# A change to a kernel

A Trainium2 kernel in raw Bass. Each change is traced through the code before it is run; then its result is given, and at the end why.

## The inputs

From the reference program:

~~~python
kernel_name = 'mk_decoder_preln_d4_seqx_r4_38baa7'
~~~

The reference program's inputs, by name, type and shape:

~~~text
x: float32 [16, 128, 256]
ctx_768: float32 [16, 128, 192]
L0_attn_Wq: float32 [256, 256]
L0_attn_bq: float32 [256]
L0_attn_Wk: float32 [256, 256]
L0_attn_bk: float32 [256]
L0_attn_Wv: float32 [256, 256]
L0_attn_bv: float32 [256]
L0_attn_Wo: float32 [256, 256]
L0_attn_bo: float32 [256]
L0_xattn_Wq: float32 [256, 256]
L0_xattn_bq: float32 [256]
L0_xattn_Wk: float32 [192, 256]
L0_xattn_bk: float32 [256]
L0_xattn_Wv: float32 [192, 256]
L0_xattn_bv: float32 [256]
L0_xattn_Wo: float32 [256, 256]
L0_xattn_bo: float32 [256]
L0_xattn_ln_gamma: float32 [256]
L0_xattn_ln_beta: float32 [256]
L0_ffn_Wr: float32 [256, 32]
L0_ffn_br: float32 [32]
L0_ffn_Wg_s: float32 [256, 128]
L0_ffn_bg_s: float32 [128]
L0_ffn_Wu_s: float32 [256, 128]
L0_ffn_bu_s: float32 [128]
L0_ffn_Wd_s: float32 [128, 256]
L0_ffn_bd_s: float32 [256]
L0_ffn_Wg: float32 [32, 256, 128]
L0_ffn_bg: float32 [32, 128]
L0_ffn_Wu: float32 [32, 256, 128]
L0_ffn_bu: float32 [32, 128]
L0_ffn_Wd: float32 [32, 128, 256]
L0_ffn_bd: float32 [32, 256]
L1_attn_W_q: float32 [256, 256]
L1_attn_W_k: float32 [256, 256]
L1_attn_W_v: float32 [256, 256]
L1_attn_W_o: float32 [256, 256]
L1_attn_centers: float32 [16, 64, 16]
L1_attn_log_scales: float32 [16, 64]
L1_attn_amplitudes: float32 [16, 64]
L1_xattn_Wq: float32 [256, 1024]
L1_xattn_Wk: float32 [192, 1024]
L1_xattn_Wv: float32 [192, 1024]
L1_xattn_Wo: float32 [1024, 256]
L1_xattn_bo: float32 [256]
L1_ffn_w_gate: float32 [1024, 256]
L1_ffn_w_up: float32 [1024, 256]
L1_ffn_w_down: float32 [256, 1024]
L2_attn_norm_w: float32 [256]
L2_attn_out_w_blk: float32 [256, 512]
L2_attn_out_b_blk: float32 [256]
L2_attn_f_in_w: float32 [1288, 256]
L2_attn_f_conv_w: float32 [768, 4]
L2_attn_f_conv_b: float32 [768]
L2_attn_f_dt_bias: float32 [8]
L2_attn_f_A_log: float32 [8]
L2_attn_f_D: float32 [8]
L2_attn_f_gnorm_w: float32 [512]
L2_attn_f_out_w: float32 [256, 512]
L2_attn_b_in_w: float32 [1288, 256]
L2_attn_b_conv_w: float32 [768, 4]
L2_attn_b_conv_b: float32 [768]
L2_attn_b_dt_bias: float32 [8]
L2_attn_b_A_log: float32 [8]
L2_attn_b_D: float32 [8]
L2_attn_b_gnorm_w: float32 [512]
L2_attn_b_out_w: float32 [256, 512]
L2_xattn_Wq: float32 [256, 512]
L2_xattn_Wk: float32 [192, 512]
L2_xattn_Wv: float32 [192, 512]
L2_xattn_Wout: float32 [512, 256]
L2_xattn_bout: float32 [256]
L2_ffn_Wg: float32 [256, 8]
L2_ffn_W1: float32 [8, 256, 512]
L2_ffn_W2: float32 [8, 512, 256]
L3_attn_proj_w: float32 [256, 256]
L3_attn_proj_b: float32 [256]
L3_attn_wq: float32 [16, 16, 16]
L3_attn_wk: float32 [16, 16, 16]
L3_xattn_Wq: float32 [256, 512]
L3_xattn_Wk: float32 [192, 512]
L3_xattn_Wv: float32 [192, 512]
L3_xattn_Wo: float32 [512, 256]
L3_xattn_bo: float32 [256]
L3_ffn_W_fc: float32 [1024, 256]
L3_ffn_b_fc: float32 [1024]
L3_ffn_A_fc: float32 [16, 256]
L3_ffn_B_fc: float32 [1024, 16]
L3_ffn_W_proj: float32 [256, 1024]
L3_ffn_b_proj: float32 [256]
L3_ffn_A_proj: float32 [16, 1024]
L3_ffn_B_proj: float32 [256, 16]
~~~

## The kernel

This version passes the check below. Parts that the changes do not touch are left out, as marked.

~~~python
from contextlib import ExitStack, contextmanager
import itertools
from itertools import count
import numpy as np
import concourse.bass as bass
from concourse import mybir
F32 = mybir.dt.float32
BF16 = mybir.dt.bfloat16
F32R = mybir.dt.float32r
I32 = mybir.dt.int32
ALU = mybir.AluOpType
ACT = mybir.ActivationFunctionType
AX = mybir.AxisListType
P = 128
# ... lines 15 to 19 left out
GT = GROUP * SEQ
TOKENS = BATCH * SEQ
PAD = 32
# ... lines 23 to 26 left out
def sl(i, n=P):
    return slice(i * n, (i + 1) * n)
# ... lines 29 to 32 left out
        self.side, self.coming, self.issued, self.mine = "left", [], [0, 0], 1
# ... lines 34 to 93 left out
        self.engine, self.sem, self.count = engine, sem, 0
# ... lines 95 to 99 left out
    part = Part("load", "loaded")
# ... lines 101 to 118 left out
    part = Part("land", "late")
# ... lines 120 to 131 left out
def gemm_part(k, title, jobs, banks=range(8)):
# ... lines 133 to 135 left out
    for _, _, _, engine, _ in jobs:
        place.append((engine, counts[engine]))
        counts[engine] += 1
    part = Part(title, "product_ready act_took dve_took")
    def bank(n):
        rows, columns = jobs[n][:2]
        return k.ps[0:rows, banks[n % B], 0:columns]
# ... lines 143 to 181 left out
        for i, block in enumerate(blocks):
# ... lines 183 to 203 left out
def feature_jobs(dst, weights, source, rows, width, bias=None, n0=0):
    jobs = []
# ... lines 206 to 210 left out
def token_pairs(k, source, rows, j, weights, columns, bias=None):
# ... lines 212 to 215 left out
def residual_jobs(k, g, source, tiles, weights, bias=None):
    jobs = []
# ... lines 218 to 225 left out
        last = nc.vector.bn_stats(k.stats[:, j, :], source(j))
    link(last)
    for j in range(GROUP):
        last = nc.vector.bn_aggr(k.moments[:, j, :], k.stats[:, j, :])
# ... lines 230 to 237 left out
    part = Part("norm", "step measured rooted normed turned")
# ... lines 239 to 278 left out
def sb(k, stack, name, shape, dtype=F32):
    k.names += 1
    return stack.enter_context(k.nc.sbuf_tensor(f"{name}_{k.names}", shape, dtype, side=k.side))
# ... lines 282 to 284 left out
    k.side = {"left": "right", "right": "left"}[mine]
    yield
    k.side = mine
# ... lines 288 to 306 left out
def l0_attn(k):
    nc = k.nc
    n = "L0_attn_"
    HEADS = 4
    with ExitStack() as stack:
# ... lines 312 to 318 left out
        side = sb(k, stack, "side", [P, 2])
# ... lines 320 to 329 left out
        minus_peak, total, share = (sb(k, stack, f"attn_{m}", [P, 2, 4, HEADS]) for m in ("minus_peak", "total", "share"))
# ... lines 331 to 358 left out
        mixed_bank, project_bank = k.ps[:, 7, 0:DIM], k.ps[:, 7, DIM:2 * DIM]
# ... lines 360 to 372 left out
        for s_ in slots:
            here = list(jobs_of(s_))
            g_, step_ = norm_of(s_)
# ... lines 376 to 388 left out
        with phase(k, "attention", names) as (block, s_):
# ... lines 390 to 399 left out
            def _(pe):
                def score(b, half):
# ... lines 402 to 462 left out
                for s in slots:
                    jobs = jobs_of(s)
                    coming, here, done = 0 <= s + 1 < BATCH, 0 <= s < BATCH, 0 <= s - 1 < BATCH
# ... lines 466 to 487 left out
            def _(dve):
# ... lines 489 to 513 left out
                def take(b):
                    dve.wait_ge(s_["mixed"], b + 1)
                    if b >= 2:
                        dve.wait_ge(s_["projected"], b - 1)
                    v_.tensor_copy(oT[:, b % 2, :, :].rearrange("p a t -> p (a t)"), mixed_bank).then_inc(s_["taken"], 1)
# ... lines 519 to 521 left out
                    v_.tensor_tensor(k.x[:, b, :], project_bank, k.x[:, b, :], ALU.add).then_inc(s_["added"], 1)
# ... lines 523 to 533 left out
                for s in slots:
                    jobs = jobs_of(s)
# ... lines 536 to 560 left out
            def _(act):
# ... lines 562 to 594 left out
                for s in slots:
                    jobs = jobs_of(s)
# ... lines 597 to 616 left out
                    nc.gpsimd.tensor_tensor(x, x, bo[:, :].unsqueeze(1).broadcast_to([P, GROUP, DIM]), ALU.add).then_inc(s_["biased"], 1)
# ... lines 618 to 631 left out
def cross_attention(k, layer, heads, wo_name, bo_name, kept=None, ternary_ahead=False):
    nc = k.nc
    W = heads * 64
    T = W // P
# ... lines 636 to 638 left out
    with ExitStack() as stack:
# ... lines 640 to 659 left out
        peak, total, share = (sb(k, stack, f"attn_{m}", [P, 2, 2, 4]) for m in ("peak", "total", "share"))
# ... lines 661 to 664 left out
        mixed_bank, query_bank, first_bank, second_bank = (k.ps[:, n, :] for n in (4, 5, 6, 7))
# ... lines 666 to 694 left out
        with phase(k, "cross", names) as (block, s_):
# ... lines 696 to 711 left out
            def _(pe):
                done = {"double": 0, "project": 0, "xturn": 0}
# ... lines 714 to 740 left out
                def score(n):
# ... lines 742 to 906 left out
                    v_.tensor_tensor(x, first_bank[:, 0:DIM], x, ALU.add).then_inc(s_["added"], 1)
# ... lines 908 to 934 left out
            def _(act):
# ... lines 936 to 958 left out
                def take(n):
                    act.wait_ge(s_["mixed"], n + 1)
                    if n >= 2:
                        act.wait_ge(s_["projected"], n - 1)
                    nc.scalar.activation(oT[:, n % 2, :, :], mixed_bank.rearrange("p (a t) -> p a t", a=4), ACT.Copy).then_inc(s_["taken"], 1)
# ... lines 964 to 1001 left out
                    nc.gpsimd.tensor_tensor(x, x, bo[:, :].unsqueeze(1).broadcast_to([P, GROUP, DIM]), ALU.add).then_inc(s_["biased"], 1)
# ... lines 1003 to 1017 left out
class Kept:
    JOBS = [(kind, g, i) for g in range(GROUPS) for kind in ("keys", "values") for i in range(2)]
# ... lines 1020 to 1022 left out
        self.k, self.layer, self.RING = k, layer, ring
# ... lines 1024 to 1040 left out
        job, part = divmod(number, 3)
# ... lines 1042 to 1056 left out
    def take(self, act, job, banks, staging):
        act.wait_ge(self.made, job + 1)
        if job >= self.RING:
            act.wait_ge(self.stored[job % self.RING], 16 * (job // self.RING))
        for n in range(2):
            last = self.k.nc.scalar.activation(staging[:, job % self.RING, n, :], banks[n], ACT.Copy)
        last.then_inc(self.took, 1)
# ... lines 1064 to 1080 left out
def l0_xattn(k):
    nc = k.nc
    n = "L0_xattn_"
    HEADS = 4
    LENGTHS, OUTER, INNER = slice(0, 2 * GROUP), slice(2 * GROUP, 3 * GROUP), slice(3 * GROUP, 4 * GROUP)
    with ExitStack() as stack:
# ... lines 1087 to 1092 left out
        side = sb(k, stack, "side", [P, 2])
# ... lines 1094 to 1110 left out
        minus_peak, total, share = (sb(k, stack, f"attn_{m}", [P, 2, 4, HEADS]) for m in ("minus_peak", "total", "share"))
# ... lines 1112 to 1115 left out
        mixed_bank, project_bank = k.ps[:, 7, 0:DIM], k.ps[:, 7, DIM:2 * DIM]
# ... lines 1117 to 1158 left out
        with phase(k, "attention", names) as (block, s_):
# ... lines 1160 to 1168 left out
            def _(pe):
                def score(b, half):
# ... lines 1171 to 1187 left out
                def make(job):
# ... lines 1189 to 1191 left out
                    if job_before(at) is not None:
                        by, done = taken_by[job_before(at)]
# ... lines 1194 to 1242 left out
                for s in slots:
                    first, second, late = jobs_of(s)
                    coming, here, done = 0 <= s + 1 < BATCH, 0 <= s < BATCH, 0 <= s - 1 < BATCH
# ... lines 1246 to 1274 left out
            def _(dve):
# ... lines 1276 to 1318 left out
                def take(b):
                    dve.wait_ge(s_["mixed"], b + 1)
                    if b >= 2:
                        dve.wait_ge(s_["projected"], b - 1)
                    v_.tensor_copy(oT[:, b % 2, :, :].rearrange("p a t -> p (a t)"), mixed_bank).then_inc(s_["taken"], 1)
# ... lines 1324 to 1490 left out
            def _(pool):
                g_ = nc.gpsimd
# ... lines 1493 to 1540 left out
def l0_ffn(k):
    nc = k.nc
    E, TOP, INNER = 32, 8, 128
# ... lines 1544 to 1546 left out
    FIRST = (0, 4, 12)
    CHUNKS = ((0,), (1, 2), (3,))
# ... lines 1549 to 1556 left out
    with ExitStack() as stack:
# ... lines 1558 to 1561 left out
        before = sb(k, stack, "before", [P, P])
# ... lines 1563 to 1589 left out
        share = sb(k, stack, "share", [P, FIRST[2], TOP])
# ... lines 1591 to 1613 left out
        JOBS = (("x", 0, 0), ("x", 0, 1), ("route", 0), ("x", 1, 0), ("x", 1, 1), ("x", 2, 0), ("x", 2, 1),
# ... lines 1615 to 1654 left out
        with phase(k, "experts", names) as (block, s), ExitStack() as more:
# ... lines 1656 to 1868 left out
            def _(dve):
# ... lines 1870 to 1902 left out
                def mark(g):
                    T = SIZES[g]
# ... lines 1905 to 1925 left out
                    v.tensor_tensor(chosen[:, 0:T, 0:E], chosen[:, 0:T, 0:E], total[:, 0:T].unsqueeze(2).broadcast_to([P, T, E]), ALU.mult).then_inc(s["weighed"], 1)
# ... lines 1927 to 1932 left out
                def rank(g):
                    T = SIZES[g]
# ... lines 1935 to 1975 left out
                def take(u):
                    dve.wait_ge(s["downed"], u + 1)
                    if is_tile(u):
                        if u >= 4:
                            dve.wait_ge(s[f"wrote{u % 4}"], 16 * (u // 4))
                        v.tensor_copy(tile_out[:, u % 4, :], out_bank(u)).then_inc(s["out_taken"], 1)
                    else:
                        t = u - ALL
                        v.tensor_tensor(k.x[:, t, :], out_bank(u), k.x[:, t, :], ALU.add).then_inc(s["out_taken"], 1)
# ... lines 1985 to 2036 left out
def l2_ffn(k):
    nc = k.nc
    n = "L2_ffn_"
    E, INNER, TOP = 8, 512, TOKENS // 8
    M = INNER // P
    COLS = KD * INNER + M * DIM
    TILES = BATCH + E - 1
    STEPS = 15
# ... lines 2045 to 2047 left out
    with ExitStack() as stack:
# ... lines 2049 to 2051 left out
        same, earlier, before, inner, order = (sb(k, stack, m, [P, P]) for m in ("same", "earlier", "before", "inner", "order"))
# ... lines 2053 to 2069 left out
        index, share = k.place_back, k.share_back
# ... lines 2071 to 2107 left out
        with phase(k, "route", names) as (block, s), ExitStack() as more:
# ... lines 2109 to 2111 left out
            def _(sp):
# ... lines 2113 to 2115 left out
                for i in range(TILES + 4):
                    if i < TILES:
# ... lines 2118 to 2121 left out
                        sp.dma_start(tile_in[:, i % 4, :], rows_dram[sl(i), :]).then_inc(s[f"read{i % 4}"], 16)
# ... lines 2123 to 2135 left out
            def _(pe):
# ... lines 2137 to 2181 left out
                def turn(i):
                    pe.wait_ge(s[f"read{i % 4}"], 16 * (i // 4 + 1))
# ... lines 2184 to 2246 left out
            def _(dve):
# ... lines 2248 to 2256 left out
                v.reciprocal(rstd[:, :], rstd[:, :]).then_inc(s["measured"], 1)
# ... lines 2258 to 2320 left out
                def take(i):
                    dve.wait_ge(s["downed"], i + 1)
                    if i >= 4:
                        dve.wait_ge(k.wrote[i % 4], 16 * (i // 4))
                    v.tensor_copy(tile_out[:, i % 4, :], down_bank(i)).then_inc(s["taken"], 1)
# ... lines 2326 to 2337 left out
def l3_ffn(k):
    nc = k.nc
    INNER, RANK = 1024, 16
    M = INNER // P
    COPIES = 6
    DEEP = COPIES * RANK
    UP, SENSE, TURN = (0, 1, 2), 3, (6, 7)
    TURNS, SENSES = (2, 9, 19), (5, 14, 21)
    STEPS, LAG, RING, BLOCKS = GROUPS * M, 18, 4, 19
    n = "L3_ffn_"
    with ExitStack() as stack:
# ... lines 2349 to 2370 left out
        def ended_at(at):
            g, m = divmod(at - LAG, M)
            return g if m == M - 1 and 0 <= g < GROUPS else None
# ... lines 2374 to 2377 left out
        with phase(k, "feed", names) as (block, s):
            @block.sync
            def _(sp):
                fetch_next(k, sp)
                for g in range(GROUPS):
                    for half in range(KD):
                        sp.wait_ge(s["added"], KD * g + half + 1)
# ... lines 2385 to 2387 left out
            def _(pe):
# ... lines 2389 to 2453 left out
                def back(g, half):
# ... lines 2455 to 2458 left out
                    else:
                        pe.wait_ge(s["added"], KD * (g - 1) + half + 1)
# ... lines 2461 to 2491 left out
            def _(dve):
# ... lines 2493 to 2511 left out
                def measure(part):
# ... lines 2513 to 2521 left out
                    v.reciprocal(rstd[:, these], rstd[:, these]).then_inc(s["measured"], 1)
# ... lines 2523 to 2552 left out
                def add(g, half):
                    dve.wait_ge(s["backed"], KD * g + half + 1)
                    x = k.x[:, sl(g, GROUP), sl(half)]
                    v.tensor_tensor(x, k.ps[:, TURN[half], :].rearrange("p (j c) -> p j c", j=GROUP), x, ALU.add).then_inc(s["added"], 1)
# ... lines 2557 to 2587 left out
            def _(act):
# ... lines 2589 to 2592 left out
                def high_x(g):
                    act.wait_ge(s["xturned"], g + 1)
                    nc.scalar.activation(x_parts[g % 2][0][:, :, :].rearrange("p k t -> p (k t)"),
                                         k.ps[:, TURN[0]:TURN[1] + 1, :].rearrange("p k t -> p (k t)"), ACT.Copy).then_inc(s["high"], 1)
# ... lines 2597 to 2599 left out
                def gelu(at):
                    g, m = divmod(at, M)
                    act.wait_ge(s["up_made"], at + 1)
                    if at >= RING:
                        act.wait_ge(s["h_low"], at - RING + 1)
# ... lines 2605 to 2607 left out
                    nc.scalar.activation(h[:, at % RING, :], bank, ACT.Gelu, bias=bf[:, m:m + 1], scale=size[:, 0, 1:2]).then_inc(s["gelu_done"], 1)
                    nc.scalar.activation(h_parts[0][:, at % BLOCKS, :], bank, ACT.Gelu, bias=bf[:, m:m + 1],
                                         scale=size[:, 0, 1:2]).then_inc(s["gelu_done"], 1)
                def take(g, half):
                    act.wait_ge(s["downed"], M * (g + 1))
                    if g >= 1:
                        act.wait_ge(s["backed"], KD * (g - 1) + half + 1)
                    nc.scalar.activation(oT[:, half, :], out_bank(g, half), ACT.Identity, bias=bp[:, half:half + 1]).then_inc(s["taken"], 1)
# ... lines 2616 to 2638 left out
            def _(pool):
                link = Link(pool, s["readied"])
                g_ = nc.gpsimd
# ... lines 2642 to 2652 left out
def l1_attn(k):
    nc = k.nc
    H, D, C = 16, 16, 64
    PAIRS, T, R = H // 2, 2, 4
    VW, PW = D + 1, 2 * D
    n = "L1_attn_"
    yield []
    with ExitStack() as stack:
# ... lines 2661 to 2674 left out
        pooled, sums = sb(k, stack, "pooled", [P, GROUP, PAIRS, PW]), sb(k, stack, "sums", [P, GROUP, PAIRS, PW])
        share, oT = sb(k, stack, "share", [P, T, GT]), sb(k, stack, "oT", [P, T, GT])
        TOP, LAST = 8, BATCH - GROUP
# ... lines 2678 to 2706 left out
        JOBS = [w for g in SLOTS for w in slot_work(g) if w[0] != "round"]
# ... lines 2708 to 2712 left out
        def bank(job):
            if job[:2] == ("project", GROUPS - 1):
                return k.ps[:, job[2], :]
            return k.ps[:, 4 + JOBS.index(job) % 4, :]
        names = "tables wq_in wk_in wv_in wo_in squared_centers summed exped_scales prepared cleared measured rooted normed squared made act_took dve_took rounds exped capped step combined halved"
        with phase(k, "affinity", names) as (block, s):
# ... lines 2719 to 2733 left out
            def _(pe):
                def sum_squares():
# ... lines 2736 to 2741 left out
                    last.then_inc(s["summed"], 1)
# ... lines 2743 to 2836 left out
            def _(act):
                def raise_round(work):
# ... lines 2839 to 2842 left out
                    for b in range(R):
                        p = R * t + b
                        if kind == "k":
                            done = nc.scalar.activation(near_k[:, p, :], k.ps[:, b, :], ACT.Exp)
                        else:
                            done = nc.scalar.activation(near_q[:, p, :], k.ps[:, b, :], ACT.Exp, bias=shift[:, p:p + 1], scale=scales[:, p:p + 1])
                        done.then_inc(s["exped"], 1)
                def take(job):
                    kind, g, i = job
                    job_made(act, job)
                    if kind == "x":
                        nc.scalar.activation(xT[:, i, :], bank(job), ACT.Copy).then_inc(s["act_took"], 1)
                    elif kind == "pool":
                        if i >= 2:
                            job_made(act, ("turn", g, i - 2))
                        elif g:
                            job_made(act, ("turn", g - 1, i + 2))
                        nc.scalar.activation(gathered[:, i % 2, :], bank(job)[:, 0:2 * P], ACT.Copy).then_inc(s["act_took"], 1)
                    else:
                        nc.scalar.activation((qT if kind == "q" else kT)[g % 2][:, i, :], bank(job), ACT.Copy).then_inc(s["act_took"], 1)
# ... lines 2863 to 2883 left out
            def _(dve):
                v = nc.vector
                link = Link(dve, s["step"])
                def prepare():
# ... lines 2888 to 2904 left out
                    dve.wait_ge(s["summed"], 1)
# ... lines 2906 to 2928 left out
                def measure(g):
# ... lines 2930 to 2938 left out
                    v.reciprocal(k.rstd[:, :], k.rstd[:, :]).then_inc(s["measured"], 1)
# ... lines 2940 to 2946 left out
                def take(job):
                    kind, g, i = job
                    job_made(dve, job)
                    source = bank(job)
                    if kind == "v":
                        last = v.tensor_copy(values[g % 2][:, i, 0:H * VW].rearrange("p (h d) -> p h d", d=VW)[:, :, 0:D],
                                             source[:, 0:DIM].rearrange("p (h d) -> p h d", d=D))
                    elif kind == "project":
                        last = v.tensor_tensor(row(g, i), source[:, 0:DIM], row(g, i), ALU.add)
                    elif kind == "turn":
                        for side in range(2):
                            rows = sl(side, C)
                            found = source[rows, 0:2 * P].rearrange("p (a d) -> p a d", d=PAD)
                            by = amplitude[rows, :].unsqueeze(2).broadcast_to([C, PAIRS, D])
                            v.tensor_tensor(pooled[rows, i, :, sl(side, D)], found[:, :, 0:D], by, ALU.mult)
                            last = v.tensor_tensor(sums[rows, i, :, sl(side, D)], found[:, :, D:VW].broadcast_to([C, PAIRS, D]), by, ALU.mult)
                    elif kind == "sum":
                        last = v.tensor_scalar(share[:, i, :], source, 1e-6, None, ALU.add)
                    else:
                        link(v.reciprocal(share[:, i, :], share[:, i, :]))
                        last = v.tensor_tensor(oT[:, i, :], source, share[:, i, :], ALU.mult)
                    last.then_inc(s["dve_took"], 1)
                    if kind == "sum":
                        job_taken(dve, job)
# ... lines 2971 to 2982 left out
                def mix_in_halves():
                    g = GROUPS - 1
                    read = sum("dve" in takers(j) for j in JOBS[:JOBS.index(("sum", g, 0))])
                    for t in range(T):
                        job_made(dve, ("sum", g, t))
                        v.tensor_scalar(share[:, t, :], bank(("sum", g, t)), 1e-6, None, ALU.add).then_inc(s["dve_took"], 1)
                    dve.wait_ge(s["dve_took"], read + T)
                    job_made(dve, ("mix", g, T - 1))
                    for half in range(2):
                        columns = sl(half, GT // 2)
# ... lines 2993 to 3021 left out
            def _(pool):
# ... lines 3023 to 3025 left out
                nc.gpsimd.memset(sums[:, :, :, :], 0.0).then_inc(s["cleared"], 1)
# ... lines 3027 to 3037 left out
def l1_ffn(k):
    nc = k.nc
    INNER = 1024
    M = INNER // P
    CHUNK = 512
# ... lines 3043 to 3046 left out
    with ExitStack() as stack:
# ... lines 3048 to 3076 left out
        def jobs_of(slot):
            if slot < 0:
                return [("x", 0)]
            jobs = [("x", slot + 1)] if slot + 1 < GROUPS else []
# ... lines 3081 to 3085 left out
        JOBS = [job for slot in range(-1, GROUPS + 1) for job in jobs_of(slot)]
        TAKER = {"x": "act", "hidden": "act", "spread": "dve", "down": "dve"}
        def bank(job):
            return k.ps[:, 6 + JOBS.index(job) % 2, :]
# ... lines 3090 to 3095 left out
        with phase(k, "ternary", names) as (block, s):
# ... lines 3097 to 3191 left out
            def _(act):
# ... lines 3193 to 3195 left out
                def add_up(i, landed_, summed):
                    act.wait_ge(landed_, 16)
                    nc.scalar.activation(junk, flat[i], ACT.Abs, accum_out=size[:, i, 0:1]).then_inc(summed, 1)
                def take(job):
                    job_made(act, job)
                    source = bank(job).bitcast(BF16).rearrange("p (m t) -> p m t", m=2)
                    if job[0] == "x":
                        nc.scalar.activation(xTb[job[1] % 2][:, :, :], source, ACT.Copy).then_inc(s["act_took"], 1)
                    else:
                        _, g, i = job
                        if i == 0 and g >= 1:
                            job_made(act, ("down", g - 1, GROUP // 2 - 1))
                        nc.scalar.activation(hiddenT[:, 2 * i:2 * i + 2, :], source, ACT.Copy).then_inc(s["act_took"], 1)
# ... lines 3209 to 3230 left out
            def _(dve):
# ... lines 3232 to 3241 left out
                def measure(g):
# ... lines 3243 to 3249 left out
                    v.reciprocal(k.rstd[:, :], k.rstd[:, :]).then_inc(s["measured"], 1)
# ... lines 3251 to 3327 left out
def l2_attn(k):
    nc = k.nc
    INNER, STATE, HEADS, WIDTH, TAPS = 512, 128, 8, 64, 4
    M, CH = INNER // P, (INNER + 2 * STATE) // P
    COLS = 2 * INNER + 2 * STATE + HEADS
    JOBS = CH + M
# ... lines 3334 to 3336 left out
    FIRST = 6
    n = "L2_attn_"
    ways = "fb"
    with ExitStack() as stack:
# ... lines 3341 to 3354 left out
        with ExitStack() as inner:
# ... lines 3356 to 3376 left out
            def _(dve, s):
# ... lines 3378 to 3388 left out
                v.reciprocal(roots[:, 1, :], roots[:, 1, :]).then_inc(s["measured"], 1)
# ... lines 3390 to 3453 left out
        with phase(k, "scan", names) as (block, s):
# ... lines 3455 to 3459 left out
            def _(pe):
# ... lines 3461 to 3476 left out
                def sum_decays(g):
# ... lines 3478 to 3481 left out
                    last.then_inc(s["summed"], 1)
# ... lines 3483 to 3536 left out
                def spread(u, h):
# ... lines 3538 to 3547 left out
                    nc.tensor.matmul(k.ps[:, h % 2, :].rearrange("p (j t) -> p j t", j=GROUP), ident[:, :],
                                     masked[d][:, :].unsqueeze(1).broadcast_to([P, GROUP, P]), start=False, stop=True).then_inc(s["spread"], 1)
# ... lines 3550 to 3691 left out
            def _(pool):
                g_ = nc.gpsimd
                for u in range(-2, UNITS + 1):
                    if is_unit(u):
                        for h in range(HEADS):
# ... lines 3697 to 3699 left out
                            g_.tensor_tensor(lasting[:, h, :, :], lasting[:, h, :, :], pairs[:, :, :], ALU.mult).then_inc(s["weighted"], 1)
                    g = norm_in(u)
                    if g is not None:
# ... lines 3703 to 3707 left out
                        for j in range(GROUP):
                            last = g_.tensor_tensor(k.x[:, GROUP * g + j, :], k.x[:, GROUP * g + j, :], out_b[:, :], ALU.add)
                        last.then_inc(s["biased"], 1)
                    if is_unit(u):
                        for m in range(M):
                            pool.wait_ge(s["skipped"], M * u + m + 1)
                            pool.wait_ge(s["gated"], M * u + m + 1)
                            g_.tensor_tensor(y[u % 2][:, m, :], y[u % 2][:, m, :], gate[u % 2][:, m, :], ALU.mult).then_inc(s["multiplied"], 1)
# ... lines 3716 to 3720 left out
                            g_.tensor_tensor(squares[:, min(m, 1), :], y[u % 2][:, m, :], y[u % 2][:, m, :], ALU.mult).then_inc(s["squared"], 1)
                            if m >= 1:
                                pool.wait_ge(s["squared"], SQUARINGS * u + 2 * m)
                                g_.tensor_tensor(squares[:, 0, :], squares[:, 0, :], squares[:, 1, :], ALU.add).then_inc(s["squared"], 1)
            @block.vector
            def _(dve):
                v = nc.vector
                link = Link(dve, s["step"])
                def take_inputs(u, j):
# ... lines 3730 to 3733 left out
                    v.tensor_tensor(inputs[:, j, :].rearrange("p (h d) -> p h d", d=WIDTH), bank,
                                    dt[:, u % 2, j, :].unsqueeze(2).broadcast_to([P, HEADS, WIDTH]), ALU.mult).then_inc(s["took_inputs"], 1)
# ... lines 3736 to 3748 left out
                def measure(g):
# ... lines 3750 to 3757 left out
                    link(v.reciprocal(roots[:, 0, :], roots[:, 0, :]))
                    link(v.tensor_tensor(roots[:, 1, :], k.moments[:, :, 1], roots[:, 0, :], ALU.mult))
                    link(v.tensor_scalar(roots[:, 1, :], roots[:, 1, :], LN_EPS, None, ALU.add))
                    v.reciprocal(roots[:, 1, :], roots[:, 1, :]).then_inc(s["measured"], 1)
                def norm(g):
                    need(dve, "rooted", g)
                    need(dve, "biased", g)
# ... lines 3765 to 3776 left out
                def take_raw(g):
                    dve.wait_ge(s["raw"], g + 1)
                    v.tensor_tensor(raw[:, :, :, :].rearrange("p d j h -> p j d h"),
                                    k.ps[:, 7, 0:64].rearrange("p (j d h) -> p j d h", j=GROUP, d=2),
                                    dt_bias[:, :].rearrange("p (d h) -> p d h", d=2).unsqueeze(1).broadcast_to([P, GROUP, 2, HEADS]),
# ... lines 3782 to 3784 left out
                def plus_one(g):
# ... lines 3786 to 3791 left out
                    link(v.reciprocal(all_of(late), all_of(late)))
                    v.tensor_tensor(all_of(late), all_of(late), all_of(e), ALU.mult)
                    link(v.tensor_tensor(all_of(miss), all_of(miss), all_of(e), ALU.mult))
                def decays(g):
# ... lines 3796 to 3799 left out
                    v.tensor_tensor(decay[:, :, :, :], dt[:, :, :, :], rate[:, :].rearrange("p (d h) -> p d h", d=2).unsqueeze(2)
                                    .broadcast_to([P, 2, GROUP, HEADS]), ALU.mult).then_inc(s["decayed"], 1)
                def split(g):
                    dve.wait_ge(s["summed"], g + 1)
# ... lines 3804 to 3813 left out
                def mean(u):
                    dve.wait_ge(s["square_sums"], u + 1)
                    need(dve, "added", GROUP * (u - 1))
                    at = 128 + GROUP * (u % 2)
                    link(v.tensor_scalar(scale[u % 2][:, :], k.ps[:, 7, at:at + GROUP], 1.0 / INNER, LN_EPS, ALU.mult, ALU.add))
                    v.reciprocal(scale[u % 2][:, :], scale[u % 2][:, :]).then_inc(s["meant"], 1)
                def skip(u, m):
                    dve.wait_ge(s["mixed"], M * u + m + 1)
                    v.scalar_tensor_tensor(y[u % 2][:, m, :], conved[u % 2][:, m, :], small[way(u), "D"][:, m:m + 1],
                                           k.ps[:, 5 + (9 * u + 5 + m) % 2, :], ALU.mult, ALU.add).then_inc(s["skipped"], 1)
                def add(u, j):
                    if j == 0:
                        dve.wait_ge(s["scaled"], u + 1)
                        dve.wait_ge(s["biased"], u // 2 + 1)
                    dve.wait_ge(s["left"], GROUP * u + j + 1)
                    x = k.x[:, GROUP * (u // 2) + j, :]
                    v.scalar_tensor_tensor(x, k.ps[:, j % 2, 0:DIM], scale[u % 2][:, j:j + 1], x, ALU.mult, ALU.add).then_inc(s["added"], 1)
# ... lines 3831 to 3861 left out
def l3_attn(k):
    nc = k.nc
    H, D = 16, 16
    QT = TOKENS // P
    PAIRS, TILE = H // 2, P // 2
    Q_PARTS, K_PARTS, PLACES = (0, 0, 1), (0, 1, 0), (0, D, 2 * D + 2)
    DEEP = 3 * D + 2
    VW = D + 1
    CHUNK = 512
    CHUNKS = TOKENS // CHUNK
# ... lines 3872 to 3874 left out
    with ExitStack() as stack:
# ... lines 3876 to 3882 left out
        values = sb(k, stack, "values", [P, QT, H, VW])
# ... lines 3884 to 3886 left out
        with ExitStack() as inner:
# ... lines 3888 to 3892 left out
            with phase(k, "split", names) as (block, s):
# ... lines 3894 to 4019 left out
                def _(pool):
                    for r in range(4):
                        pool.wait_ge(k.wrote[r], 16 * len(range(r, k.tiles_back, 4)))
                    for t in range(BATCH):
                        nc.gpsimd.indirect_dma_start(expert_rows[:, t, :], None, k.expert_back[:, :],
                                                     bass.IndirectOffsetOnAxis(k.place_back[:, t:t + 1], 0)).then_inc(k.gathered[2 + t // GROUP], 16)
                    for i in range(2):
                        for side in range(2):
                            row0 = TILE * side + 2 * D
# ... lines 4029 to 4034 stand in the diff
        attn = sb(k, stack, "attn", [P, RING, CHUNK])
        head_values = sb(k, stack, "head_values", [P, 2, 2, QT, PAD])
# ... lines 4037 to 4049 stand in the diff
            r = (n + LEAD) // SPAN - 1
            return r if (n + LEAD) % SPAN == i and 0 <= r < UNITS else None
        def ended_at(n, i):
            u = n // SPAN - 1
# ... lines 4054 to 4068 stand in the diff
            def _(sp):
                for pair in range(PAIRS):
                    if pair >= 2:
                        sp.wait_ge(s["scored"], CHUNKS * SPAN * (pair - 1))
                    for a in range(2):
                        for side, (dst, order) in enumerate(((queries[pair % 2], Q_PARTS), (keys[pair % 2], K_PARTS))):
                            for place, part in zip(PLACES, order):
                                row0, to = (side * 2 + part) * DIM + (2 * pair + a) * D, TILE * a + place
                                sp.dma_start(dst[to:to + D, :].bitcast(F32), parts_dram[row0:row0 + D, :]).then_inc(loaded[pair % 2], 16)
                        to = TILE * a + 2 * D
# ... lines 4079 to 4081 left out
            def _(pe):
                def slot_free(job):
                    if slot_of[job] >= SB:
                        pe.wait_ge(s["read"], slot_of[job] - SB + 1)
                    else:
                        pe.wait_ge(s["value_took"], QT // 2)
                def value(i):
                    if i >= SB:
                        pe.wait_ge(s["value_took"], i - SB + 1)
# ... lines 4091 to 4095 left out
                    last.then_inc(s["value_made"], 1)
                def score(n):
                    u, i = n // SPAN, n % SPAN
                    pair, c, kt, a = u // CHUNKS, u % CHUNKS, i // 2, i % 2
# ... lines 4100 to 4102 left out
                    slot_free(("score", n))
                    nc.tensor.matmul(bank(("score", n)), keys[pair % 2][rows, sl(kt)], queries[pair % 2][rows, sl(c, CHUNK)],
                                     start=True, stop=True).then_inc(s["scored"], 1)
                def probe(p):
                    pair, t, c, a = p // (CHUNKS * SPAN), p // 8 % QT, p // 2 % 4, p % 2
                    rows = slice(TILE * a, TILE * a + DEEP)
                    if p % (CHUNKS * SPAN) == 0:
                        pe.wait_ge(loaded[pair % 2], 16 * 14 * (pair // 2 + 1))
                    if p >= PB and p % 2 == 0:
                        pe.wait_ge(s["maxed"], (p - PB) // 2 + 1)
                    last = nc.tensor.matmul(k.ps[:, SB + p % PB, :], queries[pair % 2][rows, sl(t)], keys[pair % 2][rows, sl(c, CHUNK)],
                                            start=True, stop=True)
# ... lines 4115 to 4138 stand in the diff
                    value(i)
                for n in steps:
                    if n < 16 - LEAD and n % 4 == 0:
                        value(4 + (n + LEAD) // 4)
                    if n % 2 == 0:
                        for p in (n + LEAD, n + LEAD + 1):
                            if p < TOTAL:
                                probe(p)
                        if scored(n):
# ... lines 4148 to 4157 stand in the diff
                v.memset(head_values[:, :, :, :, :], 0.0).then_inc(s["cleared"], 1)
                def peak_of(p):
                    r, i, at = p // SPAN, p % SPAN // 2, SB + p % PB
                    if i == 0 and r >= 2:
                        dve.wait_ge(s["peaked"], r - 1)
                    dve.wait_ge(s["probed"], p // 2 + 1)
                    v.tensor_reduce(peaks[:, r % 2, i // CHUNKS, :, i % CHUNKS], k.ps[:, at:at + 2, :], AX.X, ALU.max).then_inc(s["maxed"], 1)
                def peak_of_all(r):
                    dve.wait_ge(s["maxed"], 16 * (r + 1))
                    if r >= 2:
                        dve.wait_ge(s["parted"], r - 1)
                    v.tensor_reduce(peak[:, r % 2, :, :], peaks[:, r % 2, :, :, :], AX.X, ALU.max, negate=True).then_inc(s["peaked"], 1)
                def turn_rows(r):
                    dve.wait_ge(s["parted"], r + 1)
                    if r >= 2:
                        dve.wait_ge(s["raised"], 8 * (r - 1))
# ... lines 4174 to 4181 stand in the diff
                        if p % 2:
                            peak_of(p - 1)
                        if p % SPAN == SPAN - 1:
                            peak_of_all(p // SPAN)
                    if row_at(n, TURN) is not None:
                        turn_rows(row_at(n, TURN))
                    if ended_at(n, DIVIDE) is not None:
                        divide(ended_at(n, DIVIDE))
            @block.scalar
            def _(act):
                def exp(n):
                    act.wait_ge(s["scored"], n + 1)
                    if n >= RING:
                        act.wait_ge(s["mixed"], (n - RING) // 4 + 1)
                    nc.scalar.activation(attn[:, n % RING, :], bank(("score", n)), ACT.Exp, scale=1.0 / 16.0).then_inc(s["read"], 1)
                def take_values(i):
                    act.wait_ge(s["value_made"], i + 1)
                    nc.scalar.activation(values[:, 2 * i:2 * i + 2, :, 0:D], k.ps[:, i % SB, :].rearrange("p (o h d) -> p o h d", o=2, d=D),
                                         ACT.Copy).then_inc(s["value_took"], 1)
                def out(u):
# ... lines 4202 to 4228 stand in the diff
                    if pair >= 2:
                        pool.wait_ge(s["mixed"], 8 * CHUNKS * (pair - 1))
                    g_.tensor_copy(head_values[:, pair % 2, :, :, 0:VW],
                                   values[:, :, sl(pair, 2), :].rearrange("p t a v -> p a t v")).then_inc(s["fetched"], 1)
                    done["fetched"] += 1
                def part(r):
                    pool.wait_ge(s["peaked"], r + 1)
# ... lines 4236 to 4238 left out
                    link(g_.tensor_copy(out[:, :, :, 0].bitcast(F32R), m))
                    g_.tensor_tensor(out[:, :, :, 1], m, out[:, :, :, 0], ALU.subtract).then_inc(s["parted"], 1)
                    done["parted"] += 1
                def lay_rows(r):
                    pair, c = r // CHUNKS, r % CHUNKS
                    pool.wait_ge(s["rows_turned"], r + 1)
                    pool.wait_ge(loaded[pair % 2], 16 * 14 * (pair // 2 + 1))
                    for name, count in done.items():
                        if count:
                            pool.wait_ge(s[name], count)
                    for a in range(2):
                        row0 = TILE * a + 2 * D
                        rows = queries[pair % 2][row0:row0 + 2, sl(c, CHUNK)].rearrange("p (b q t) -> p b q t", b=4, q=4)
# ... lines 4252 to 4272 stand in the diff
                    whole = values[:, 2 * i:2 * i + 2, :, 0:D]
                    g_.tensor_tensor(whole, whole, bp_all[:, :].rearrange("p (h d) -> p h d", d=D).unsqueeze(1).broadcast_to([P, 2, H, D]),
                                     ALU.add).then_inc(s["biased"], 1)
                landed(k, pool)
                for i in range(QT // 2):
                    add_bias(i)
                pool.wait_ge(s["biased"], QT // 2)
                link(g_.memset(peak_parts[:, :, :, :, :], 0.0))
                fetch(0)
                for n in steps:
                    if n + LEAD < TOTAL and (n + LEAD) % SPAN == SPAN - 1:
                        part((n + LEAD) // SPAN)
                    if row_at(n, RAISE) is not None:
# ... lines 4286 to 4293 stand in the diff
    n = "L0_xattn_"
    for m in "qkvo":
        w[n + "W" + m] = i[n + "W" + m]
    for m in ("bq", "bk", "bv", "bo", "ln_gamma", "ln_beta"):
        w[n + m] = np.repeat(row(i[n + m]), P, axis=0)
    n = "L0_ffn_"
    w[n + "Wr"], w[n + "br"] = i[n + "Wr"], row(i[n + "br"])
# ... lines 4301 to 4328 left out
    w[n + "b_fc"], w[n + "b_proj"] = columns(i[n + "b_fc"]), columns(i[n + "b_proj"])
# ... lines 4330 to 4339 left out
    for m in ("log_scales", "amplitudes"):
        w[n + m] = columns(i[n + m].reshape(-1))
# ... lines 4342 to 4345 left out
    w[n + "norm_w"], w[n + "out_b"] = columns(i[n + "norm_w"]), np.repeat(row(i[n + "out_b_blk"]), P, axis=0)
# ... lines 4347 to 4352 left out
    for number, d in enumerate("fb"):
# ... lines 4354 to 4356 left out
        w[m + "gnorm_w"], w[m + "conv_b"] = columns(i[m + "gnorm_w"]), columns(i[m + "conv_b"])
        w[m + "conv_w"] = i[m + "conv_w"].reshape(6, P, 4).transpose(1, 0, 2)
        w[m + "D"] = columns(np.repeat(i[m + "D"], 64))
# ... lines 4360 to 4362 left out
    w[n + "proj_b"], w[n + "proj_b_all"] = columns(i[n + "proj_b"]), np.repeat(row(i[n + "proj_b"]), P, axis=0)
# ... lines 4364 to 4383 left out
        k.side = ("left", "right")[i % 2]
# ... lines 4385 to 4398 left out
def build(nc, w, out):
    with ExitStack() as stack:
# ... lines 4401 to 4403 left out
        k.ps = stack.enter_context(nc.psum_tensor("ps", [P, 8, 512], F32))
# ... lines 4405 to 4410 left out
        k.scan = {m: stack.enter_context(nc.semaphore(f"scan_{m}")) for m in (
            "high_x low_x gate_read took_raw normed_x pool_step weighted mixed skipped multiplied squared square_sums meant scaled left added".split())}
# ... lines 4413 to 4429 left out
def pad_heads(a, axis):
    a = np.moveaxis(a, axis, -1)
    b = np.zeros(a.shape[:-1] + (16, PAD), a.dtype)
    b[..., :16] = a.reshape(a.shape[:-1] + (16, 16))
    return np.ascontiguousarray(np.moveaxis(b.reshape(a.shape[:-1] + (16 * PAD,)), -1, axis))
def columns(b):
# ... lines 4436 to 4444 left out
def lay_out(i):
# ... lines 4446 to 4453 left out
    w[n + "bq"], w[n + "bk"] = columns(i[n + "bq"]), columns(i[n + "bk"])
    for m in ("bv", "bo"):
        w[n + m] = np.repeat(row(i[n + m]), P, axis=0)
    w["side"] = np.tile(np.repeat(np.eye(2, dtype=np.float32), 16, axis=0), (4, 1))
# ... lines 4458 to 4474 left out
~~~

## The check

Each version is built for the chip and then run in the instruction-level simulator with its race detector on. The run must end, and the outputs must be finite and agree with the reference within bounds. A version can fail by a data race, a semaphore race, a deadlock, NaN or inf, wrong values, a read of memory that it has not written, or a refusal by the build. The simulator fills memory that was never written with NaN and refuses most reads of bytes that still belong to an earlier tile. The race detector takes semaphore waits and drains, with what follows from them, as order. Queue order serves between TensorE's matmuls and transposes, except in the row-tile case below; on another engine it does not order a compute instruction's write after an earlier compute instruction's read, whatever the distance. It also counts as data races, when nothing orders them, two engines on one PSUM bank and 32-partition quadrant, reads included; two matmuls from different row tiles of one tiling mode into one bank and quadrant; and two Pool instructions in which different Q7 cores both read or both write the same 16 partitions, the cores being counted from each operand's start partition. A wait on an engine's compute instruction covers its earlier compute instructions. Most reads of SBUF or PSUM bytes last written under another tensor's name are refused, padding included.

## Change 1, to the kernel above

~~~diff
--- before.py
+++ after.py
@@ -4029,6 +4029,7 @@
                             nc.gpsimd.memset(keys[i][row0:row0 + 2, :].bitcast(F32), 1.0).then_inc(s["lined"], 1)
                     pool.wait_ge(s["lined"], 4)
         RING, SPAN, LEAD = 16, 2 * QT, 48
+        HALF = CHUNK // 2
         SB, PB = 3, 4
         UNITS = PAIRS * CHUNKS
         TOTAL = UNITS * SPAN
@@ -4037,13 +4038,11 @@
         peaks = sb(k, stack, "peaks", [P, 2, 4, 2, CHUNKS])
         peak = sb(k, stack, "peak", [P, 2, 4, 2])
         peak_parts, peak_rows = (sb(k, stack, m, [P, 2, 4, 2, PAD]) for m in ("peak_parts", "peak_rows"))
-        output = sb(k, stack, "output", [P, CHUNK])
-        unturned = sb(k, stack, "unturned", [P, 4, 4, PAD])
-        sums, fresh = sb(k, stack, "sums", [P, 4, 2, VW]), sb(k, stack, "fresh", [P, 4, 2, D])
-        share = sb(k, stack, "share", [P, 4, 2])
-        mixed_bank = k.ps[:, 7, :]
+        output = sb(k, stack, "output", [P, HALF])
+        unturned, fresh = sb(k, stack, "unturned", [P, 2, 4, PAD]), sb(k, stack, "fresh", [P, 2, 4, D])
+        share = sb(k, stack, "share", [P, 2, 4])
         steps = range(-LEAD, TOTAL + SPAN)
-        OUT, UNTURN, SUM, DIVIDE, TURN, RAISE = 6, 15, 17, 24, 5, 8
+        OUT, UNTURN, DIVIDE, TURN, RAISE = 9, 15, 24, 5, 8
         def scored(n):
             return 0 <= n < TOTAL
         def row_at(n, i):
@@ -4054,15 +4053,17 @@
             return u if n % SPAN == i and 0 <= u < UNITS else None
         slot_of = {}
         for n_ in steps:
-            jobs = [("score", n_)] if scored(n_) else []
-            if ended_at(n_, UNTURN) is not None:
-                jobs.append(("unturn", ended_at(n_, UNTURN)))
+            jobs = [("unturn", ended_at(n_, UNTURN))] if ended_at(n_, UNTURN) is not None else []
+            if scored(n_):
+                jobs.append(("score", n_))
             for job in jobs:
                 slot_of[job] = len(slot_of)
         def bank(job):
             return k.ps[:, slot_of[job] % SB, :]
+        def mixed_bank(u):
+            return k.ps[:, 7, sl(u % 2, HALF)]
         names = ("loaded0 loaded1 pool_step cleared fetched probed maxed peaked parted rows_turned raised scored read mixed outed "
-                 "unturned summed shared added value_made value_took biased")
+                 "unturned shared added value_made value_took biased")
         with phase(k, "heads", names) as (block, s):
             loaded = [s[f"loaded{i}"] for i in range(2)]
             @block.sync
@@ -4115,24 +4116,23 @@
                     if p % 2:
                         last.then_inc(s["probed"], 1)
                 def mix(m, half):
-                    u, part = m // 8, m % 8
-                    columns = sl(half, CHUNK // 2)
-                    if half == 0:
-                        pe.wait_ge(s["read"], slot_of["score", 4 * m + 3] + 1)
-                    if part == 0 and half == 0:
+                    u, block = m // 8, 2 * (m % 8) + half
+                    pe.wait_ge(s["read"], slot_of["score", 4 * m + 2 * half + 1] + 1)
+                    if block == 0:
                         pe.wait_ge(s["fetched"], u // CHUNKS + 1)
-                        if u >= 1:
-                            pe.wait_ge(s["outed"], u)
+                        if u >= 2:
+                            pe.wait_ge(s["outed"], u - 1)
                     for strip in range(4):
-                        last = nc.tensor.matmul(mixed_bank[sl(strip, PAD), columns], head_values[:, u // CHUNKS % 2, strip % 2, 2 * part + strip // 2, :],
-                                                attn[:, (4 * m + strip) % RING, columns], start=part == 0 and half == 0, stop=part == 7 and half == 1,
+                        side, a = strip // 2, strip % 2
+                        last = nc.tensor.matmul(mixed_bank(u)[sl(strip, PAD), :], head_values[:, u // CHUNKS % 2, a, block, :],
+                                                attn[:, (4 * m + 2 * half + a) % RING, sl(side, HALF)], start=block == 0, stop=block == QT - 1,
                                                 skip_group_check=True)
                     if half == 1:
                         last.then_inc(s["mixed"], 1)
                 def unturn(u):
                     pe.wait_ge(s["outed"], u + 1)
                     slot_free(("unturn", u))
-                    for b in range(4):
+                    for b in range(2):
                         last = nc.tensor.transpose(bank(("unturn", u))[:, sl(b)], output[:, sl(b)], k.ident[:, :])
                     last.then_inc(s["unturned"], 1)
                 for i in range(4):
@@ -4148,10 +4148,10 @@
                             score(n)
                         if scored(4 * (n // 4 - 2)):
                             mix(n // 4 - 2, n % 4 // 2)
+                        if ended_at(n + 1, UNTURN) is not None:
+                            unturn(ended_at(n + 1, UNTURN))
                         if scored(n + 1):
                             score(n + 1)
-                    if ended_at(n, UNTURN) is not None:
-                        unturn(ended_at(n, UNTURN))
             @block.vector
             def _(dve):
                 v = nc.vector
@@ -4174,8 +4174,10 @@
                     v.transpose(peak_rows[:, r % 2, :, :, :].rearrange("p b a c -> p (b a c)"),
                                 peak_parts[:, r % 2, :, :, :].rearrange("p b a c -> p (b a c)")).then_inc(s["rows_turned"], 1)
                 def divide(u):
-                    dve.wait_ge(s["summed"], u + 1)
-                    v.reciprocal(share[:, :, :].unsqueeze(3), sums[:, :, :, D:VW]).then_inc(s["shared"], 1)
+                    dve.wait_ge(s["read"], slot_of["unturn", u] + 1)
+                    if u >= 1:
+                        dve.wait_ge(s["added"], 2 * u)
+                    v.reciprocal(share[:, :, :].unsqueeze(3), unturned[:, :, :, D:VW]).then_inc(s["shared"], 1)
                 for n in steps:
                     p = n + LEAD
                     if p < TOTAL:
@@ -4202,27 +4204,27 @@
                     act.wait_ge(s["mixed"], 8 * (u + 1))
                     if u >= 1:
                         act.wait_ge(s["unturned"], u)
-                    nc.scalar.activation(output[:, :], mixed_bank, ACT.Copy).then_inc(s["outed"], 1)
+                    nc.scalar.activation(output[:, :], mixed_bank(u), ACT.Copy).then_inc(s["outed"], 1)
                 def take(u):
                     act.wait_ge(s["unturned"], u + 1)
                     if u >= 1:
-                        act.wait_ge(s["summed"], u)
-                    nc.scalar.activation(unturned[:, :, :, :].rearrange("p b a w -> p (b a w)"), bank(("unturn", u)),
+                        act.wait_ge(s["added"], 2 * u)
+                    nc.scalar.activation(unturned[:, :, :, :].rearrange("p b c w -> p (b c w)"), bank(("unturn", u))[:, 0:HALF],
                                          ACT.Copy).then_inc(s["read"], 1)
                 for i in range(QT // 2):
                     take_values(i)
                 for n in steps:
+                    if ended_at(n, UNTURN) is not None:
+                        take(ended_at(n, UNTURN))
                     if scored(n):
                         exp(n)
                     if ended_at(n, OUT) is not None:
                         out(ended_at(n, OUT))
-                    if ended_at(n, UNTURN) is not None:
-                        take(ended_at(n, UNTURN))
             @block.gpsimd
             def _(pool):
                 link = Link(pool, s["pool_step"])
                 g_ = nc.gpsimd
-                done = {"fetched": 0, "parted": 0, "summed": 0, "added": 0}
+                done = {"fetched": 0, "parted": 0, "added": 0}
                 def fetch(pair):
                     if pair == 0:
                         pool.wait_ge(s["cleared"], 1)
@@ -4252,21 +4254,18 @@
                         for quarter in range(4):
                             g_.tensor_copy(rows[:, :, quarter, :], peak_rows[PAD * quarter:PAD * quarter + 2, r % 2, :, a, :]).then_inc(s["raised"], 1)
                     pool.wait_ge(s["raised"], 8 * (r + 1))
-                def add_halves(u):
-                    pool.wait_ge(s["read"], slot_of["unturn", u] + 1)
-                    if u >= 1:
-                        pool.wait_ge(s["shared"], u)
-                        pool.wait_ge(s["added"], 2 * u)
-                    g_.tensor_tensor(sums[:, :, :, :], unturned[:, :, 0:2, 0:VW], unturned[:, :, 2:4, 0:VW], ALU.add).then_inc(s["summed"], 1)
-                    done["summed"] += 1
                 def add(u):
                     pair, c = u // CHUNKS, u % CHUNKS
                     pool.wait_ge(s["shared"], u + 1)
-                    g_.tensor_tensor(fresh[:, :, :, :], sums[:, :, :, 0:D], share[:, :, :].unsqueeze(3).broadcast_to([P, 4, 2, D]),
+                    if u >= 1:
+                        pool.wait_ge(s["added"], 2 * u)
+                    g_.tensor_tensor(fresh[:, :, :, :], unturned[:, :, :, 0:D], share[:, :, :].unsqueeze(3).broadcast_to([P, 2, 4, D]),
                                      ALU.mult).then_inc(s["added"], 1)
                     pool.wait_ge(s["added"], 2 * u + 1)
-                    x = k.x[:, sl(c, 4), sl(pair, 2 * D)].rearrange("p b (a d) -> p b a d", a=2)
-                    g_.tensor_tensor(x, x, fresh[:, :, :, :], ALU.add).then_inc(s["added"], 1)
+                    for b in range(2):
+                        x = k.x[:, 4 * c + b:4 * c + b + 3:2, sl(pair, 2 * D)].rearrange("p s (a d) -> p s a d", a=2)
+                        last = g_.tensor_tensor(x, x, fresh[:, b, :, :].rearrange("p (s a) d -> p s a d", s=2), ALU.add)
+                    last.then_inc(s["added"], 1)
                     done["added"] += 2
                 def add_bias(i):
                     pool.wait_ge(s["value_took"], i + 1)
@@ -4286,8 +4285,6 @@
                         lay_rows(row_at(n, RAISE))
                     if n > 0 and n % (CHUNKS * SPAN) == CHUNKS * SPAN - 16 and n // (CHUNKS * SPAN) + 1 < PAIRS:
                         fetch(n // (CHUNKS * SPAN) + 1)
-                    if ended_at(n, SUM) is not None:
-                        add_halves(ended_at(n, SUM))
                     if ended_at(n, DIVIDE) is not None:
                         add(ended_at(n, DIVIDE))
 def lay_out_rest(i, w):
~~~

### Trace

1. Hunks in order.
   - `HALF = CHUNK // 2` is 256.
   - `output` shrinks to [P, 256] and `unturned` to [P, 2, 4, ...]; `fresh` becomes [P, 2, 4, ...] and `share` [P, 2, 4], of the same size as before. `sums`, `SUM` and semaphore `summed` go. OUT moves from 6 to 9.
   - `slot_of` now puts an unturn before the score of its step.
   - `mixed_bank(u)` becomes one 256-column half of PSUM bank 7, chosen by u % 2.
   - `mix` gets a new block index, new operands, a later `read` wait, and a wait `outed >= u - 1` for u >= 2 in place of `outed >= u` for u >= 1.
   - `unturn` does two transposes and is issued before score(n + 1).
   - `divide` waits on `read` and `added`, and reads `unturned`.
   - `out` and `take` change operands, and `take` comes before exp.
   - Pool loses `add_halves`. `add` reads `unturned` and adds into k.x by two strided instructions.

2. Constants. `peak_of_all` waits for 16 * (r + 1) maxima, one for each pair of probes, so SPAN is 32 and QT is 16. `peaks` and the row layout go with CHUNKS = 4. UNITS is then 32.

3. Operands of `mix`. Score n has kt = i // 2 and a = i % 2. For m = 9, half = 1 (u = 1): block = 2 * 1 + 1 = 3 and attn index 36 + 2 + a, so i = 6 + a and kt = 3. Values and scores agree. Strip = 2 * side + a writes partitions 32 * strip and reads columns sl(side, 256). The stationary operand is [128, 32], the moving one [128, 256], and the output is [32, 256] in a quadrant of its own. All are legal, and shapes match.

4. Accumulation flags. Does `start=block == 0` of unit 1 spoil unit 0, which shares bank 7? The Trainium skill's PSUM page says such a matmul clears bits over the whole 2 KiB bank in its quadrant, not data. Unit 0's block 15 was issued earlier on the same queue, so no group is open when the clear comes, and unit 0's sums stay. The values survive.

5. Token mapping. Transpose b yields rows of token tile b inside each side, with columns strip * 32 + w. `unturned[:, b, 2*side+a, w]` belongs to tile 4c + 2*side + b. `k.x[:, 4 * c + b:4 * c + b + 3:2, ...]` gives tiles 4c + b and 4c + b + 2, which are s = side 0 and 1. `fresh[:, b]` split as (s a) matches. Column D is the sum over all 16 blocks now, so dropping the add of halves is right.

6. Who orders ACT's read of bank 7 against PE's next unit? ACT's `out(u-1)` reads `mixed_bank(u-1)` at n = 32u + 9, after exp(32u + 9) and before exp(32u + 10). Take u = 1: out(0) is placed after exp(41) and waits `mixed >= 8`. PE's mix(8, 0) is issued at n = 40, after score(40) and before score(41). exp(41) waits for `scored >= 42`, and matmuls complete in order, so mix(8, 0) is finished before out(0) starts. That first mix is ordered.

7. The next one is mix(8, 1), at n = 42. Its wait is `read >= slot_of["score", 35] + 1`. Block is 1, so neither the fetched nor the outed wait is met. Just ahead of it, score(42) waits through `slot_free` for the read three slots back, score 39; no unturn slot lies between, as unturn(0) comes before score 47. Thus PE may run mix(8, 1) once exp(39) is done, while ACT runs out(0), which is released by score 41 and exp(41). Unit 1's `if u >= 2` skips even the outed wait.

8. Could a later wait catch it? The first `read` wait that covers out(0) is the one for score 42's read: score(45) in slot order, issued at n = 44 after mix(9, 0). So mix(8, 1) and mix(9, 0) both precede any cover. Probes wait on `maxed`, which DVE raises from probes, `peaked` and `parted`; none of these waits on `outed`. In the other direction out(0) waits only `mixed >= 8`, reached at n = 38, so it does not wait for mix(8, 1) either. Lines 4100 to 4102 inside `score` are left out; nothing printed there orders this.

9. Are disjoint columns enough? mix(8, 1) writes columns 256 to 511 of bank 7 in all four quadrants, and out(0) reads columns 0 to 255 of bank 7 in all four. The PSUM page has TensorE writes and ScalarE reads of one bank and quadrant collide at disjoint columns also, and the check counts the pair. For a middle unit, u = 10: `outed >= 9` means out(8) is done, while out(9) reads the same bank beside mix(80, 1). The same hole appears at every u from 1 to 31.

10. Remaining places. `take(u)` waits `added >= 2u`, so Pool's read of `unturned` for u - 1 and, through `shared`, DVE's reciprocal are over. `divide` has the same wait for `share`. `add` waits `added >= 2u` before rewriting `fresh`. Its two k.x instructions touch different tiles on the same partitions, and the second carries the increment, covering the first.

11. Progress. PE's unturn(u) at n + 1 = 32(u+1) + 15 waits for out(u) at step 9, which ACT reaches with scores up to 9 only. ACT's take sits before exp 15 and PE's unturn before score 15, matching the slots. For u = 31, n = 1038 is even, and the call is reached outside the `scored` guard. No cycle appears. The padding columns of `head_values` are zeroed, so `output` is finite and fully written.

12. Weighing. Arithmetic, slots and progress hold. The shared bank 7 does not: splitting it by columns lets PE write unit u while ACT still reads unit u - 1, first at mix(8, 1) against out(0). The forecast is a PSUM bank conflict reported as a data race, with nothing else met before it.

Verdict before the run: it fails with a data race (chance of passing: 4 in 100).

### Result

The version failed with a data race.

~~~text
PsumBankConflict: PSUM bank conflict (core 0): Activation READ(ps) and the earlier PE WRITE(ps) both use PSUM bank 7, partitions 0-31, and nothing orders them: the earlier instruction is PE instruction #8717 and engine Activation is only synchronized with PE instructions through #8713.
Prior Instruction I-34661 :  PE Matmult wait:S[heads14_read]>=36 out=[dt.float32@ps_set+3840:[[4096, 32], [1, 256]]] in=[dt.float32@attn_335_set+1024:[[8192, 128], [1, 256]], dt.float32@head_values_336_set+32:[[2048, 128], [1, 32]]] start_tensor_calc=False stop_tensor_calc=False tile_size=(128, 32) tile_position=(0, 0) 
Current Instruction I-42189 : ACT Activation wait:S[heads14_mixed]>=8 out=[dt.float32@output_341_set:[[256, 128], [1, 256]]] in=[dt.float32@ps_set+3584:[[4096, 128], [1, 256]], 0, 1, 0] func=ActivationFunctionType.Copy  update:S[heads14_outed]++1
~~~

## Trying a fix

Steps 7 to 9 found this. PE instruction #8717, with `read` >= 36, is mix(8, 1) at offset 3840, column 256 of bank 7. The Activation read at 3584 is out(0), released by `mixed` >= 8 and ordered only after #8713.

~~~diff
--- before.py
+++ after.py
@@ -4043,5 +4043,5 @@
         share = sb(k, stack, "share", [P, 2, 4])
         steps = range(-LEAD, TOTAL + SPAN)
-        OUT, UNTURN, DIVIDE, TURN, RAISE = 9, 15, 24, 5, 8
+        OUT, UNTURN, DIVIDE, TURN, RAISE = 6, 15, 24, 5, 8
         def scored(n):
             return 0 <= n < TOTAL
@@ -4121,6 +4121,6 @@
                     if block == 0:
                         pe.wait_ge(s["fetched"], u // CHUNKS + 1)
-                        if u >= 2:
-                            pe.wait_ge(s["outed"], u - 1)
+                        if u >= 1:
+                            pe.wait_ge(s["outed"], u)
                     for strip in range(4):
                         side, a = strip // 2, strip % 2
~~~

Each unit's first mix now waits for the previous unit's read, so bank 7 has one user at a time. With OUT at 9 that wait would deadlock: out(0) would follow exp(41), whose score comes after mix(8, 0). At 6, out(0) needs only score(38) and mix(7, 1), both issued earlier. The remaining risk is a hidden fault in the new take, divide or add, whose printed waits appear complete. Chance of passing: 90 in 100.

The patched version passed the check.

The pass confirms that the `outed` wait, with OUT at 6, orders the bank's users; the patched version was not run on a chip. It does not test the forecast's deadlock at OUT = 9, nor either hunk alone. The patch cures the fault. It gives up the overlap between `out(u-1)` and unit u's mixes, so alternating the halves by `u % 2` now buys none. The rest of the change stays.

## Why change 1 failed

The deciding rule is that two engines on one PSUM bank and 32-partition quadrant need an order between them, whatever the columns. It comes from the Trainium skill's PSUM page and from the check. Before the change, `if u >= 1: pe.wait_ge(s["outed"], u)` held every mix of unit u behind the read of unit u - 1. On a chip, by that page, the harm comes when the accesses overlap: `PSUM_COLLISION` and wrong data in the read.

The trace in hindsight. The forecast was right, and by the real cause. Steps 7 to 9 decided it, and they hold. The message settles the doubt in step 8 about left-out lines 4100 to 4102: nothing there orders the pair. One detail of step 1 is false: the `read` wait of `mix` is not later. At half 0 it moved from score 4m + 3 to the earlier score 4m + 1, and at half 1 it names score 4m + 3, which the wait at half 0 covered before. The forecast does not rest on that detail. Step 2 inferred SPAN and QT from the count of maxima and CHUNKS from `peaks` and the row layout; the message's offsets and wait values fit them. Steps 4, 5, 10 and 11 concern code that the patched version keeps largely unchanged, and its pass agrees with them. No second fault showed.

To carry over. When two engines use one PSUM bank in the same 32-partition quadrant, look for an order between their accesses, whatever the columns. Two column halves of one bank are therefore no double buffer between engines: before a reuse wait is loosened by one unit, check that the writer of the new half is still ordered after the other engine's read of the old half.
